# Attention phase of the graph kernel: the per-block destination one-hots, the first-edge row mask, and the hand-off of their shared broadcast buffer

A Trainium2 kernel in raw Bass, reviewed for correctness before it was run.

## The reference

~~~python
import numpy as np
import jax
import jax.numpy as jnp
def _softmax(x, axis=-1):
    return jax.nn.softmax(x, axis=axis)
def _gelu(x):
    return jax.nn.gelu(x, approximate=True)
def _silu(x):
    return jax.nn.silu(x)
def _sigmoid(x):
    return jax.nn.sigmoid(x)
def _layernorm(x, axis=-1, eps=1e-05):
    m = jnp.mean(x, axis=axis, keepdims=True)
    v = jnp.var(x, axis=axis, keepdims=True)
    return (x - m) / jnp.sqrt(v + eps)
def _scatter_add(tgt, idx, src, axis=0):
    return tgt.at[idx].add(src)
def _segment_sum(src, seg, n):
    return jax.ops.segment_sum(src, seg, n)
kernel_name = 'mk_gnn_ffn_d2_gnn_r8_3bb911'
def setup_inputs(seed: int=0):
    np.random.seed(seed)
    _w = jnp.asarray
    def _rec_inputs():
        import jax
        import jax.numpy as jnp
        _gk = jax.random.key(seed)
        x = -0.0002117 + 1 * jax.random.normal(jax.random.fold_in(_gk, 1), (12500, 256), jnp.float32)
        _s = jax.random.randint(jax.random.fold_in(_gk, 2), (100000,), 0, 12500, jnp.int32)
        _d = jax.random.randint(jax.random.fold_in(_gk, 3), (100000,), 0, 12500, jnp.int32)
        _loop = jnp.arange(12500, dtype=jnp.int32)
        src = jnp.concatenate([_s, _d, _loop])
        dst = jnp.concatenate([_d, _s, _loop])
        _o = jnp.argsort(dst, stable=True)
        src = src[_o]
        dst = dst[_o]
        edge_weight = jax.random.uniform(jax.random.fold_in(_gk, 13), (212500,), jnp.float32, 0.0, 0.999999)
        return (x, src, dst, edge_weight)
    x, src, dst, edge_weight = _rec_inputs()
    def _L0_gnn_setup():
        import jax, jax.numpy as jnp
        import numpy as np
        IN_C, HID_C, LAT_C = (256, 64, 32)
        def gcn_conv(x, src, dst, ew, W, b):
            N = x.shape[0]
            deg = jax.ops.segment_sum(ew, dst, num_segments=N)
            dis = jnp.where(deg > 0, jax.lax.rsqrt(jnp.maximum(deg, 1e-12)), 0.0)
            norm = dis[src] * ew * dis[dst]
            h = x @ W
            out = jax.ops.segment_sum(norm[:, None] * h[src], dst, num_segments=N)
            return out + b
        def add_self_loops(edge_index, edge_weight, N, dtype):
            loop = jnp.arange(N, dtype=edge_index.dtype)
            src = jnp.concatenate([edge_index[0], loop])
            dst = jnp.concatenate([edge_index[1], loop])
            ew = jnp.concatenate([edge_weight, jnp.ones((N,), dtype=dtype)])
            return (src, dst, ew)
        key = jax.random.key(seed)
        ks = jax.random.split(key, 12)
        N, E = (12500, 156250)
        x = jax.random.normal(ks[0], (N, IN_C), dtype=jnp.float32)
        edge_index = jax.random.randint(ks[1], (2, E), 0, N, dtype=jnp.int64)
        edge_weight = jax.random.uniform(ks[2], (E,), dtype=jnp.float32)
        s = 0.05
        return {'x': x, 'edge_index': edge_index, 'edge_weight': edge_weight, 'W1': jax.random.normal(ks[3], (IN_C, HID_C), jnp.float32) * s, 'b1': jnp.zeros((HID_C,), jnp.float32), 'W2': jax.random.normal(ks[4], (HID_C, LAT_C), jnp.float32) * s, 'b2': jnp.zeros((LAT_C,), jnp.float32), 'Wd1': jax.random.normal(ks[5], (LAT_C, HID_C), jnp.float32) * s, 'bd1': jnp.zeros((HID_C,), jnp.float32), 'Wd2': jax.random.normal(ks[6], (HID_C, IN_C), jnp.float32) * s, 'bd2': jnp.zeros((IN_C,), jnp.float32)}
    _L0_gnn_all = _L0_gnn_setup()
    _L0_gnn_in = {k: v for k, v in _L0_gnn_all.items() if k in ('W1', 'b1', 'W2', 'b2', 'Wd1', 'bd1', 'Wd2', 'bd2')}
    del _L0_gnn_all
    def _L0_ffn_setup():
        import jax, jax.numpy as jnp
        import numpy as np
        B, A = (512, 8)
        IN, OUT = (256, 256)
        SH1, SH2 = (256, 128)
        EH1, EH2 = (128, 64)
        E, TOPK = (4, 2)
        def _shared_mlp(x, W1, b1, W2, b2, W3, b3):
            h = jax.nn.relu(x @ W1 + b1)
            h = jax.nn.relu(h @ W2 + b2)
            return h @ W3 + b3
        def _experts_mlp(x, eW1, eb1, eW2, eb2, eW3, eb3):
            h = jax.nn.relu(jnp.einsum('baf,efh->ebah', x, eW1) + eb1[:, None, None, :])
            h = jax.nn.relu(jnp.einsum('ebah,ehg->ebag', h, eW2) + eb2[:, None, None, :])
            o = jnp.einsum('ebag,ego->ebao', h, eW3) + eb3[:, None, None, :]
            return jnp.moveaxis(o, 0, -1)
        key = jax.random.key(seed)
        ks = jax.random.split(key, 16)
        s = 0.05
        return {'x': jax.random.normal(ks[0], (B, A, IN), jnp.float32), 'sW1': jax.random.normal(ks[1], (IN, SH1), jnp.float32) * s, 'sb1': jnp.zeros((SH1,), jnp.float32), 'sW2': jax.random.normal(ks[2], (SH1, SH2), jnp.float32) * s, 'sb2': jnp.zeros((SH2,), jnp.float32), 'sW3': jax.random.normal(ks[3], (SH2, OUT), jnp.float32) * s, 'sb3': jnp.zeros((OUT,), jnp.float32), 'eW1': jax.random.normal(ks[4], (E, IN, EH1), jnp.float32) * s, 'eb1': jnp.zeros((E, EH1), jnp.float32), 'eW2': jax.random.normal(ks[5], (E, EH1, EH2), jnp.float32) * s, 'eb2': jnp.zeros((E, EH2), jnp.float32), 'eW3': jax.random.normal(ks[6], (E, EH2, OUT), jnp.float32) * s, 'eb3': jnp.zeros((E, OUT), jnp.float32), 'gW': jax.random.normal(ks[7], (IN, E), jnp.float32) * s, 'gb': jnp.zeros((E,), jnp.float32)}
    _L0_ffn_all = _L0_ffn_setup()
    _L0_ffn_in = {k: v for k, v in _L0_ffn_all.items() if k in ('sW1', 'sb1', 'sW2', 'sb2', 'sW3', 'sb3', 'eW1', 'eb1', 'eW2', 'eb2', 'eW3', 'eb3', 'gW', 'gb')}
    del _L0_ffn_all
    def _L1_gnn_setup():
        import jax, jax.numpy as jnp
        import numpy as np
        N, E, IN_DIM, H, D = (6250, 100000, 256, 8, 32)
        ALPHA = 0.2
        key = jax.random.key(seed)
        ks = jax.random.split(key, 6)
        feat = jax.random.normal(ks[0], (N, IN_DIM), dtype=jnp.float32)
        src = jax.random.randint(ks[1], (E,), 0, N, dtype=jnp.int32)
        dst = jax.random.randint(ks[2], (E,), 0, N, dtype=jnp.int32)
        W = jax.random.normal(ks[3], (IN_DIM, H * D), dtype=jnp.float32) * 0.05
        attn_l = jax.random.normal(ks[4], (H, D), dtype=jnp.float32)
        attn_r = jax.random.normal(ks[5], (H, D), dtype=jnp.float32)
        return {'feat': feat, 'src': src, 'dst': dst, 'W': W, 'attn_l': attn_l, 'attn_r': attn_r}
    _L1_gnn_all = _L1_gnn_setup()
    _L1_gnn_in = {k: v for k, v in _L1_gnn_all.items() if k in ('W', 'attn_l', 'attn_r')}
    del _L1_gnn_all
    def _L1_ffn_setup():
        import jax, jax.numpy as jnp
        import numpy as np
        B, S, D = (8, 512, 256)
        H = 4 * D
        CAPACITY = 0.5
        key = jax.random.key(seed)
        ks = jax.random.split(key, 6)
        x = jax.random.normal(ks[0], (B, S, D), dtype=jnp.float32)
        attention_mask = jnp.zeros((B, 1, 1, S), dtype=jnp.float32)
        wr = jax.random.normal(ks[1], (D, 1), dtype=jnp.float32) * 0.02
        br = jnp.zeros((1,), dtype=jnp.float32)
        w1 = jax.random.normal(ks[2], (D, H), dtype=jnp.float32) * 0.02
        b1 = jnp.zeros((H,), dtype=jnp.float32)
        w2 = jax.random.normal(ks[3], (H, D), dtype=jnp.float32) * 0.02
        b2 = jnp.zeros((D,), dtype=jnp.float32)
        return {'x': x, 'attention_mask': attention_mask, 'wr': wr, 'br': br, 'w1': w1, 'b1': b1, 'w2': w2, 'b2': b2}
    _L1_ffn_all = _L1_ffn_setup()
    _L1_ffn_in = {k: v for k, v in _L1_ffn_all.items() if k in ('attention_mask', 'wr', 'br', 'w1', 'b1', 'w2', 'b2')}
    del _L1_ffn_all
    return {'x': x, 'src': src, 'dst': dst, 'edge_weight': edge_weight, 'L0_gnn_W1': _L0_gnn_in['W1'], 'L0_gnn_b1': _L0_gnn_in['b1'], 'L0_gnn_W2': _L0_gnn_in['W2'], 'L0_gnn_b2': _L0_gnn_in['b2'], 'L0_gnn_Wd1': _L0_gnn_in['Wd1'], 'L0_gnn_bd1': _L0_gnn_in['bd1'], 'L0_gnn_Wd2': _L0_gnn_in['Wd2'], 'L0_gnn_bd2': _L0_gnn_in['bd2'], 'L0_ffn_sW1': _L0_ffn_in['sW1'], 'L0_ffn_sb1': _L0_ffn_in['sb1'], 'L0_ffn_sW2': _L0_ffn_in['sW2'], 'L0_ffn_sb2': _L0_ffn_in['sb2'], 'L0_ffn_sW3': _L0_ffn_in['sW3'], 'L0_ffn_sb3': _L0_ffn_in['sb3'], 'L0_ffn_eW1': _L0_ffn_in['eW1'], 'L0_ffn_eb1': _L0_ffn_in['eb1'], 'L0_ffn_eW2': _L0_ffn_in['eW2'], 'L0_ffn_eb2': _L0_ffn_in['eb2'], 'L0_ffn_eW3': _L0_ffn_in['eW3'], 'L0_ffn_eb3': _L0_ffn_in['eb3'], 'L0_ffn_gW': _L0_ffn_in['gW'], 'L0_ffn_gb': _L0_ffn_in['gb'], 'L1_gnn_W': _L1_gnn_in['W'], 'L1_gnn_attn_l': _L1_gnn_in['attn_l'], 'L1_gnn_attn_r': _L1_gnn_in['attn_r'], 'L1_ffn_attention_mask': _L1_ffn_in['attention_mask'], 'L1_ffn_wr': _L1_ffn_in['wr'], 'L1_ffn_br': _L1_ffn_in['br'], 'L1_ffn_w1': _L1_ffn_in['w1'], 'L1_ffn_b1': _L1_ffn_in['b1'], 'L1_ffn_w2': _L1_ffn_in['w2'], 'L1_ffn_b2': _L1_ffn_in['b2']}
def reference(x, src, dst, edge_weight, L0_gnn_W1, L0_gnn_b1, L0_gnn_W2, L0_gnn_b2, L0_gnn_Wd1, L0_gnn_bd1, L0_gnn_Wd2, L0_gnn_bd2, L0_ffn_sW1, L0_ffn_sb1, L0_ffn_sW2, L0_ffn_sb2, L0_ffn_sW3, L0_ffn_sb3, L0_ffn_eW1, L0_ffn_eb1, L0_ffn_eW2, L0_ffn_eb2, L0_ffn_eW3, L0_ffn_eb3, L0_ffn_gW, L0_ffn_gb, L1_gnn_W, L1_gnn_attn_l, L1_gnn_attn_r, L1_ffn_attention_mask, L1_ffn_wr, L1_ffn_br, L1_ffn_w1, L1_ffn_b1, L1_ffn_w2, L1_ffn_b2):
    import jax
    import jax.numpy as jnp
    def _L0_gnn_ref(x, edge_index, edge_weight, W1, b1, W2, b2, Wd1, bd1, Wd2, bd2):
        import jax, jax.numpy as jnp
        import numpy as np
        IN_C, HID_C, LAT_C = (256, 64, 32)
        def gcn_conv(x, src, dst, ew, W, b):
            N = x.shape[0]
            deg = jax.ops.segment_sum(ew, dst, num_segments=N)
            dis = jnp.where(deg > 0, jax.lax.rsqrt(jnp.maximum(deg, 1e-12)), 0.0)
            norm = dis[src] * ew * dis[dst]
            h = x @ W
            out = jax.ops.segment_sum(norm[:, None] * h[src], dst, num_segments=N)
            return out + b
        def add_self_loops(edge_index, edge_weight, N, dtype):
            loop = jnp.arange(N, dtype=edge_index.dtype)
            src = jnp.concatenate([edge_index[0], loop])
            dst = jnp.concatenate([edge_index[1], loop])
            ew = jnp.concatenate([edge_weight, jnp.ones((N,), dtype=dtype)])
            return (src, dst, ew)
        N = x.shape[0]
        src, dst, ew = add_self_loops(edge_index, edge_weight, N, x.dtype)
        h = jax.nn.relu(gcn_conv(x, src, dst, ew, W1, b1))
        z = jax.nn.relu(gcn_conv(h, src, dst, ew, W2, b2))
        d = jax.nn.relu(z @ Wd1 + bd1)
        x_hat = jax.nn.sigmoid(d @ Wd2 + bd2)
        return x_hat
    def _L0_ffn_ref(x, sW1, sb1, sW2, sb2, sW3, sb3, eW1, eb1, eW2, eb2, eW3, eb3, gW, gb):
        import jax, jax.numpy as jnp
        import numpy as np
        B, A = (512, 8)
        IN, OUT = (256, 256)
        SH1, SH2 = (256, 128)
        EH1, EH2 = (128, 64)
        E, TOPK = (4, 2)
        def _shared_mlp(x, W1, b1, W2, b2, W3, b3):
            h = jax.nn.relu(x @ W1 + b1)
            h = jax.nn.relu(h @ W2 + b2)
            return h @ W3 + b3
        def _experts_mlp(x, eW1, eb1, eW2, eb2, eW3, eb3):
            h = jax.nn.relu(jnp.einsum('baf,efh->ebah', x, eW1) + eb1[:, None, None, :])
            h = jax.nn.relu(jnp.einsum('ebah,ehg->ebag', h, eW2) + eb2[:, None, None, :])
            o = jnp.einsum('ebag,ego->ebao', h, eW3) + eb3[:, None, None, :]
            return jnp.moveaxis(o, 0, -1)
        all_out = _experts_mlp(x, eW1, eb1, eW2, eb2, eW3, eb3)
        shared = _shared_mlp(x, sW1, sb1, sW2, sb2, sW3, sb3)
        gates = jax.nn.softmax(x @ gW + gb, axis=-1)
        topv, topi = jax.lax.top_k(gates, TOPK)
        topw = jax.nn.softmax(topv, axis=-1)
        sel = jnp.take_along_axis(all_out, topi[:, :, None, :], axis=-1)
        gated = jnp.sum(sel * topw[:, :, None, :], axis=-1)
        return shared + gated
    def _L1_gnn_ref(feat, src, dst, W, attn_l, attn_r):
        import jax, jax.numpy as jnp
        import numpy as np
        N, E, IN_DIM, H, D = (6250, 100000, 256, 8, 32)
        ALPHA = 0.2
        n = feat.shape[0]
        ft = (feat @ W).reshape(n, H, D)
        a1 = jnp.einsum('nhd,hd->nh', ft, attn_l)
        a2 = jnp.einsum('nhd,hd->nh', ft, attn_r)
        e = jax.nn.leaky_relu(a1[src] + a2[dst], negative_slope=ALPHA)
        m = jax.ops.segment_max(e, dst, num_segments=n)
        ex = jnp.exp(e - m[dst])
        s = jax.ops.segment_sum(ex, dst, num_segments=n)
        alpha = ex / s[dst]
        msg = ft[src] * alpha[:, :, None]
        out = jax.ops.segment_sum(msg, dst, num_segments=n)
        return jax.nn.elu(out.reshape(n, H * D))
    def _L1_ffn_ref(x, attention_mask, wr, br, w1, b1, w2, b2):
        import jax, jax.numpy as jnp
        import numpy as np
        B, S, D = (8, 512, 256)
        H = 4 * D
        CAPACITY = 0.5
        b, s, d = x.shape
        weights = (jnp.einsum('bsd,do->bso', x, wr) + br)[..., 0]
        k = max(1, int(CAPACITY * s))
        kk = k - 1 if k > 1 else 1
        _, idx = jax.lax.top_k(weights, k)
        sel_idx = idx[:, :kk]
        sel = jnp.take_along_axis(x, sel_idx[:, :, None], axis=1)
        h = jax.nn.gelu(jnp.einsum('bkd,dh->bkh', sel, w1) + b1)
        y = jnp.einsum('bkh,hd->bkd', h, w2) + b2
        w_sel = jnp.take_along_axis(weights, sel_idx, axis=1)
        y = y * w_sel[..., None]
        batch_idx = jnp.arange(b)[:, None]
        processed = jnp.zeros_like(x).at[batch_idx, sel_idx].set(y)
        return processed + x
    edge_index = jnp.stack([src, dst])
    x = x + _L0_gnn_ref(_layernorm(x, axis=-1), edge_index, edge_weight, L0_gnn_W1, L0_gnn_b1, L0_gnn_W2, L0_gnn_b2, L0_gnn_Wd1, L0_gnn_bd1, L0_gnn_Wd2, L0_gnn_bd2)
    x = x + _L0_ffn_ref(_layernorm(x, axis=-1)[None], L0_ffn_sW1, L0_ffn_sb1, L0_ffn_sW2, L0_ffn_sb2, L0_ffn_sW3, L0_ffn_sb3, L0_ffn_eW1, L0_ffn_eb1, L0_ffn_eW2, L0_ffn_eb2, L0_ffn_eW3, L0_ffn_eb3, L0_ffn_gW, L0_ffn_gb)[0]
    x = x + _L1_gnn_ref(_layernorm(x, axis=-1), src, dst, L1_gnn_W, L1_gnn_attn_l, L1_gnn_attn_r)
    x = x + _L1_ffn_ref(_layernorm(x, axis=-1)[None], L1_ffn_attention_mask, L1_ffn_wr, L1_ffn_br, L1_ffn_w1, L1_ffn_b1, L1_ffn_w2, L1_ffn_b2)[0]
    return x
_drawn_inputs = setup_inputs
def setup_inputs(seed=0):
    import zlib
    import numpy as np
    out = dict(_drawn_inputs(seed))
    spreads = {'L0_gnn_b1': (0.0, 0.8),
     'L0_gnn_b2': (0.0, 0.8),
     'L0_gnn_bd1': (0.0, 0.704),
     'L0_gnn_bd2': (0.0, 0.293),
     'L0_ffn_sb1': (0.0, 0.35),
     'L0_ffn_sb2': (0.0, 0.1),
     'L0_ffn_sb3': (0.0, 0.1),
     'L0_ffn_eb1': (0.0, 0.8),
     'L0_ffn_eb2': (0.0, 0.425),
     'L0_ffn_eb3': (0.0, 0.1),
     'L0_ffn_gb': (0.0, 0.28),
     'L1_ffn_b1': (0.0, 0.8),
     'L1_ffn_b2': (0.0, 0.8)}
    factors = {'edge_weight': 8.0,
     'L0_gnn_W1': 8.0,
     'L0_gnn_W2': 8.0,
     'L0_gnn_Wd1': 8.0,
     'L0_gnn_Wd2': 4.907,
     'L1_ffn_wr': 4.503,
     'L1_ffn_w1': 5.56,
     'L1_ffn_w2': 5.192}
    for name, (base, spread) in spreads.items():
        noise = np.random.default_rng([zlib.crc32(name.encode()), seed]).standard_normal(out[name].shape)
        drawn = base * np.exp(spread * noise) if base else spread * noise
        out[name] = jnp.asarray(drawn.astype(out[name].dtype))
    for name, factor in factors.items():
        out[name] = (out[name] * factor).astype(out[name].dtype)
    return out
~~~

## The kernel before

This version failed with a data race:

~~~text
RaceCondition: Single-core race (core 0)
WRITE(att_bc) without proper synchronization with prior op READ(att_bc) which is DVE instruction #10599, but this WRITE is only synchronized with DVE instructions through #10598. The current op is SDMA packets on HWDGE queue of SP (qSPDynamicHW) engines 0,1,2,3,4,5,6,7,8,9,10,11,12,13,14,15 (#85 on engine 0).
Prior Instruction I-9391 : DVE TensorScalarPtr out=[dt.float32@att_other_set:[[3, 128], [1, 1]]] in=[dt.bfloat16@att_bc_set:[[2048, 128], [1, 1]], dt.float32@row_set:[[1, 128], [1, 1]]] op0=AluOpType.not_equal reverse0=False op1=AluOpType.bypass reverse1=False apply_transpose=False is_tensor_scalar_addr=False is_scalar_tensor_tensor=False is_tensor_tensor_scan=False negate_second_output=False  update:S[att_chain]++1
Current Instruction I-6684 :  SP DMACopy wait:S[att_t_ready]>=1 out=[dt.bfloat16@att_bc_set:[[2048, 128], [1, 2048]]] in=[dt.bfloat16@places_set+2048:[[0, 128], [1, 2048]]] queue=qSPDynamicHW mode=Copy oob_is_err=True cce_op=AluOpType.bypass single_packet=False ant_dge_precooked=True  update:S[att_bc_loaded]+=16
~~~

Parts that the change does not touch are left out, as marked.

~~~python
import numpy as np
import concourse.bass as bass
from concourse import mybir
from contextlib import ExitStack
F32, BF16, I32 = mybir.dt.float32, mybir.dt.bfloat16, mybir.dt.int32
ALU, ACT, AX = mybir.AluOpType, mybir.ActivationFunctionType, mybir.AxisListType
P = 128
N, D = 12500, 256
E = 212500
TILES = -(-E // P)
TB = -(-TILES // P)
GW = 4
WIN = -(-N // P)
GROUPS = -(-WIN // GW)
W = GROUPS * GW
NP = W * P
SECT = 8
UNROLL = 4 * SECT
BLOCKS = -(-(TILES + WIN - 1) // UNROLL)
STEPS = BLOCKS * UNROLL
QUAD = 4
WBITS = 7
assert W <= 1 << WBITS
SB = -(-STEPS // P)
SP = SB * P
assert (STEPS - 1) - (TILES - 1) < W
CH1, CH2 = 64, 32
HEADS, HD = 8, 32
HID = 4 * D
TOP = N // 2 - 1
RW = HEADS * (HD + 1) + HEADS
EPS = 1e-5
FAR = 1 << 20
NEG = -1e38
# ... lines 35 to 58 left out
class Phase:
# ... lines 60 to 68 left out
    def sb(self, name, shape, dt=F32):
        return self.stack.enter_context(self.nc.sbuf_tensor(f"{self.name}_{name}", shape, dt))
    def ps(self, name, shape, dt=F32):
        return self.stack.enter_context(self.nc.psum_tensor(f"{self.name}_{name}", shape, dt))
    def sem(self, name):
        self.sems.append(self.nc.alloc_semaphore(f"{self.name}_{name}"))
# ... lines 75 to 79 left out
def constants(nc, K):
    with Phase(nc, "const") as ph:
# ... lines 82 to 85 left out
        def _(pool):
# ... lines 87 to 89 left out
            pool.iota(K.real[:, :], [[P, W]], base=0, channel_multiplier=1,
                      allow_small_or_imprecise_dtypes=True).then_inc(made, 1)
            pool.iota(K.row[:, :], [[1, 1]], base=0, channel_multiplier=1,
                      allow_small_or_imprecise_dtypes=True).then_inc(made, 1)
            pool.wait_ge(made, 4)
            pool.affine_select(out=K.ident[:, :], in_=K.ident[:, :], compare_op=ALU.not_equal, fill=1.0, base=0,
                               pattern=[[-1, P]], channel_multiplier=1).then_inc(made, 1)
        @block.vector
# ... lines 98 to 103 left out
def schedule(nc, K, src, dst, ew):
    with Phase(nc, "sch") as ph:
# ... lines 106 to 121 left out
        CH = SP // 4
# ... lines 123 to 240 left out
def degrees(nc, K):
    U, NB = UNROLL // 2, 2 * BLOCKS
    with Phase(nc, "deg") as ph:
# ... lines 244 to 261 left out
        HALF = U // 2
# ... lines 263 to 359 left out
def load_x(nc, K, x):
    PIECE = 16
# ... lines 362 to 470 left out
def graph_sum(nc, K, name, table, acc, C):
    RING = 4
# ... lines 473 to 669 left out
FFN_RING = 9
def mixture(nc, K, a):
    NE, EH1, EH2, SH1, SH2 = 4, 128, 64, 256, 128
    PAIRS = NE * EH2 // P
    with Phase(nc, "moe") as ph:
# ... lines 675 to 704 left out
        S = {x: ph.sem(x) for x in names}
        block = ph.block()
        LOADS = 15
# ... lines 708 to 975 left out
def segment_flags(nc, K):
    with Phase(nc, "flag") as ph:
# ... lines 978 to 996 left out
        def _(dve):
            own = Own(dve, chain)
            own.did(dve.memset(flb[:, :, :], 0.0))
            dve.wait_ge(loaded, 48)
            own.then(dve.tensor_tensor(fl[:, :, :], ks[:, :, 1:P + 2], ks[:, :, 0:P + 1], ALU.not_equal))
            own.then(dve.tensor_scalar(fl[:, :, :], fl[:, :, :], NEG, None, ALU.mult))
            own.did(dve.tensor_copy(flb[:, :, 0:P + 1], fl[:, :, :]))
# ... lines 1004 to 1007 left out
def attention(nc, K):
    SEGS, SECTS = P // HEADS, 6
    NB, NQ, SLOTS = STEPS // SEGS, SEGS // QUAD, SECTS * SECT
    PERIOD, PARTS = 3, 3
    H1 = HD + 1
    SLOT = SEGS + 1
    WIDTH = HEADS * H1
    TURNS = NB // PERIOD
    assert PERIOD * SEGS == SLOTS and SEGS == 2 * SECT and (NB % PERIOD) * 2 < SECTS
    with Phase(nc, "att") as ph:
        idx = ph.sb("idx", [P, SLOTS], I32)
        rows = ph.sb("rows", [P, SLOTS, RW])
        sel = ph.sb("sel", [P, SEGS, P])
        bc = ph.sb("bc", [P, SEGS, P], BF16)
        sel_t = ph.sb("sel_t", [P, SEGS, P], BF16)
        a2b = ph.sb("a2b", [P, W, PARTS, HEADS], BF16)
        other = ph.sb("other", [P, PERIOD])
        a1 = ph.sb("a1", [P, SEGS, HEADS])
        a2 = ph.sb("a2", [P, P])
# ... lines 1027 to 1064 left out
        def _(sp):
            def places(n):
                sp.dma_start(bc[:, :, :].rearrange("p s e -> p (s e)"),
                             K.reld[ds(n * (SEGS * P), SEGS * P)].unsqueeze(0).to_broadcast([P, SEGS * P])
                             ).then_inc(bc_loaded, 16)
            def flags(n):
                sp.dma_start(fl[:, :], K.fld[ds(n * SEGS, SEGS), :].unsqueeze(1).to_broadcast([SEGS, HEADS, P + 2])
                             ).then_inc(fl_loaded, 16)
                for d in range(2):
                    sp.dma_start(th[0:1, d, :, 1 - d:SLOT - d],
                                 K.thd[d:d + 1, ds(n * SEGS, SEGS)].unsqueeze(1).to_broadcast([1, HEADS, SEGS])
                                 ).then_inc(th_loaded, 16)
            places(0)
            sp.wait_ge(set_up, 1)
            flags(0)
            sp.wait_ge(t_ready, 1)
            places(1)
            def body(turn, i, more):
                b = block_of(turn, i)
                if more:
                    sp.wait_ge(m_ready, b + 1)
                    flags(b + 1)
                    if not isinstance(b, int) or b + 2 < NB:
                        sp.wait_ge(t_ready, b + 2)
                        places(b + 2)
            blocks(sp, body)
        @block.gpsimd
        def _(pool):
            def section(turn, j):
                pool.wait_ge(idx_ready, turn * SECTS + j + 1)
                pool.sem_inc(taken, 1)
                for k in range(j * SECT, (j + 1) * SECT):
                    pool.indirect_dma_start(out=rows[:, k, :], out_offset=None, in_=K.ftd,
                                            in_offset=bass.IndirectOffsetOnAxis(ap=idx[:, k:k + 1], axis=0)
                                            ).then_inc(gathered[j], 16)
            with pool.Fori(0, STEPS // SLOTS) as turn:
                for j in range(SECTS):
                    section(turn, j)
            for j in range(STEPS % SLOTS // SECT):
                section(STEPS // SLOTS, j)
        @block.scalar
        def _(act):
            def take(section, j):
                act.activation(idx[:, j * SECT:(j + 1) * SECT], K.edges[:, 0, ds(section * SECT, SECT)], ACT.Copy
                               ).then_inc(idx_ready, 1)
            def attention_of(turn, i):
                for k in range(2):
                    j = 2 * i + k
                    act.wait_ge(gathered[j], turn * (SECT * 16) + SECT * 16)
                    ins = act.activation(a1[:, k * SECT:(k + 1) * SECT, :],
                                         rows[:, j * SECT:(j + 1) * SECT, HEADS * H1:RW], ACT.Copy)
                ins.then_inc(a1_ready, 1)
            def ends(n):
                act.wait_ge(row_done, n + 1)
                for d in range(2):
                    ins = act.activation(
                        rv[0:1, d, 0:HEADS * SLOT].rearrange("a (h s) -> a s h", s=SLOT)[:, 1 - d:SLOT - d, :],
                        pr[:, d, :].rearrange("a (s h) -> a s h", h=HEADS), ACT.Copy)
                ins.then_inc(row_kept, 1)
            def carries(n):
                act.wait_ge(row_scanned, n + 1)
                act.activation(rc[:, :, :, :],
                               ro[0:1, :, 1:HEADS * SLOT + 1].rearrange("a d (h s) -> a d s h", s=SLOT)[:, :, 0:SEGS, :],
                               ACT.Copy).then_inc(carry_kept, 1)
            def weights(n):
                act.wait_ge(d_ready, n + 1)
                act.activation(pe_row[:, :], df[0:1, P:P + HEADS], ACT.Exp)
                act.activation(pw, df[:, 0:P], ACT.Exp).then_inc(p_ready, 1)
            act.activation(count, K.iota[:, :], ACT.Copy).then_inc(counted, 1)
            for j in range(SECTS):
                take(j, j)
            attention_of(0, 0)
            ends(0)
            carries(0)
            weights(0)
            def body(turn, i, more):
                b = block_of(turn, i)
                n = b + 1
                def refill(k):
                    act.wait_ge(mm_done, b * SEGS + (k + 1) * SECT)
                    if not isinstance(turn, int) or 2 * b + k + SECTS < STEPS // SECT:
                        take(b * 2 + (k + SECTS), 2 * i + k)
                if more:
                    attention_of(*following(turn, i))
                refill(0)
                if more:
                    ends(n)
                    carries(n)
                    weights(n)
                refill(1)
            blocks(act, body)
        @block.tensor
        def _(pe):
            mm, turn_ = nc.tensor.matmul, nc.tensor.transpose
            def heads_turned(n):
                pe.wait_ge(a1_ready, n + 1)
                turn_(px, a1[:, :, :].rearrange("p s h -> p (s h)"), K.ident[:, :]).then_inc(x_turned, 1)
            def own_attention(n, q):
                at = [a2b[:, ds(w, 1), :, :].rearrange("p a c h -> p (a c h)")
                      for w in quad_windows(pe, K, n * NQ + q)]
                for a in at:
                    pe.lower_ap(a)
                if q == 0:
                    pe.wait_ge(t_ready, n + 1)
                    pe.wait_ge(a2_kept, n + 1)
                    gate(pe, passed)
                for k in range(QUAD):
                    s = q * QUAD + k
                    ins = mm(pa[:, s * PARTS * HEADS:(s + 1) * PARTS * HEADS], sel_t[:, s, :], at[k], start=True,
                             stop=True)
                if q == NQ - 1:
                    ins.then_inc(a_done, 1)
            def ends_turned(n):
                pe.wait_ge(local_done, n + 1)
                mm(pr[:, 0, :], mx[:, P - 1:P], K.ident[:, :], start=True, stop=True)
                mm(pr[:, 1, :], mx[:, 0:1], K.ident[:, :], start=True, stop=True).then_inc(row_done, 1)
            def carries_turned(n):
                pe.wait_ge(carry_kept, n + 1)
                for d in range(2):
                    ins = mm(pc[:, d:d + 1], rc[0:1, d, :, :].rearrange("a s h -> a (s h)"), K.ones[0:1, 0:1],
                             start=True, stop=True)
                ins.then_inc(col_done, 1)
            def maxima_turned(n):
                pe.wait_ge(m_ready, n + 1)
                turn_(pmx, mx[:, :], K.ident[:, :]).then_inc(m_turned, 1)
            def factor(n):
                pe.wait_ge(p_ready, n + 1)
                pe.wait_ge(sel_ready, n * NQ + 1)
                mm(pf, sel[0:1, 0, :], pe_row[:, :], start=True, stop=True).then_inc(f_done, 1)
            def sums(b, i, q, k0=0, k1=QUAD):
                if k0 == 0:
                    pe.wait_ge(weighed, b * NQ + q + 1)
                    pe.wait_ge(sel_ready, b * NQ + q + 1)
                for k in range(k0, k1):
                    s = q * QUAD + k
                    pe.wait_ge(added, b * SEGS + s + 1)
                    mm(pm[k][:, 0:WIDTH], sel[:, s, :], rows[:, slot(i, s), 0:WIDTH],
                       start=True, stop=True).then_inc(mm_done, 1)
            heads_turned(0)
            pe.wait_ge(split, 1)
            for q in range(NQ):
                own_attention(0, q)
            ends_turned(0)
            carries_turned(0)
            maxima_turned(0)
            def body(turn, i, more):
                b = block_of(turn, i)
                n = b + 1
                factor(b)
                sums(b, i, 0)
                sums(b, i, 1)
                if more:
                    heads_turned(n)
                    own_attention(n, 0)
                    own_attention(n, 1)
                    ends_turned(n)
                    own_attention(n, 2)
                    own_attention(n, 3)
                sums(b, i, 2)
                if more:
                    carries_turned(n)
                sums(b, i, 3, 0, 2)
                if more:
                    maxima_turned(n)
                sums(b, i, 3, 2, QUAD)
            blocks(pe, body)
        @block.vector
        def _(dve):
            own = Own(dve, chain)
            tt, scan = dve.tensor_tensor, dve.tensor_tensor_scan
            own.did(dve.memset(th[:, :, :, :], NEG))
            own.did(dve.memset(rv[:, :, :], NEG))
            own.then(dve.memset(uv[:, :, P:P + HEADS], 0.0))
            dve.sem_inc(set_up, 1)
            dve.sem_inc(added, QUAD)
            for c in range(PARTS):
                own.then(dve.tensor_copy(a2b[:, :, c, :], K.a2[:, :, :]))
                if c < PARTS - 1:
                    own.then(tt(K.a2[:, :, :], K.a2[:, :, :], a2b[:, :, c, :], ALU.subtract))
            dve.sem_inc(split, 1)
            dve.sem_inc(a2_kept, 1)
            dve.wait_ge(counted, 1)
            def hots(n, q):
                s, at = n * SEGS + q * QUAD, q * QUAD
                tt(sel[:, at:at + QUAD, :], count.unsqueeze(1).to_broadcast([P, QUAD, P]),
                   K.edges[:, 1, ds(s, QUAD)].unsqueeze(2).to_broadcast([P, QUAD, P]), ALU.is_equal
                   ).then_inc(sel_ready, 1)
            def local(n):
                dve.wait_ge(fl_loaded, n * 16 + 16)
                own.wait()
                dve.wait_ge(x_turned, n + 1)
                own.then(scan(my[:, :], fl[:, 0:P], px, NEG, ALU.add, ALU.max))
                scan(mx[:, ::-1], fl[:, P:0:-1], my[:, ::-1], NEG, ALU.add, ALU.max).then_inc(local_done, 1)
            def along(n):
                dve.wait_ge(th_loaded, n * 32 + 32)
                own.wait()
                dve.wait_ge(row_kept, n + 1)
                width = HEADS * SLOT
                flat = lambda d: th[0:1, d, :, :].rearrange("a h s -> a (h s)")
                own.did(scan(ro[0:1, 0, 1:width + 1], flat(0), rv[0:1, 0, 0:width], NEG, ALU.add, ALU.max))
                own.then(scan(ro[0:1, 1, 0:width][:, ::-1], flat(1)[:, ::-1], rv[0:1, 1, 0:width][:, ::-1], NEG,
                              ALU.add, ALU.max))
                dve.sem_inc(row_scanned, 1)
                by_head = lambda t: t.rearrange("a (h s) -> a h s", s=SLOT)
                own.did(dve.tensor_copy(by_head(rv[0:1, 0, 0:width])[:, :, 0], by_head(ro[0:1, 0, 1:width + 1])[:, :, SEGS]))
            def columns(n, i):
                dve.wait_ge(bc_loaded, n * 16 + 16)
                dve.tensor_scalar(sel_t[:, :, :], bc[:, :, :], K.row[:, 0:1], None, ALU.is_equal).then_inc(t_ready, 1)
                own.then(dve.tensor_scalar(other[:, i:i + 1], bc[:, 0, 0:1], K.row[:, 0:1], None, ALU.not_equal))
            def joined(n):
                dve.wait_ge(a_done, n + 1)
                own.then(dve.tensor_reduce(a2[:, :].rearrange("p (s h) -> p s h", h=HEADS),
                                           pa.rearrange("p (s c h) -> p s h c", c=PARTS, h=HEADS), AX.X, ALU.add))
                dve.sem_inc(a2_kept, 1)
            def whole(n):
                dve.wait_ge(col_done, n + 1)
                own.then(dve.tensor_copy(cc[:, :], pc))
                own.then(scan(my[:, :], fl[:, 0:P], mx[:, :], cc[:, 0:1], ALU.add, ALU.max))
                scan(mx[:, ::-1], fl[:, P:0:-1], my[:, ::-1], cc[:, 1:2], ALU.add, ALU.max).then_inc(m_ready, 1)
            def exponents(n):
                dve.wait_ge(m_turned, n + 1)
                own.wait()
                flat = a1[:, :, :].rearrange("p s h -> p (s h)")
                first, e = slice(0, HEADS), slice(P, P + HEADS)
                own.did(tt(uv[0:1, 0, e], rc[0:1, 0, 0, :], pmx[0:1, first], ALU.min))
                own.did(tt(uv[:, 0, 0:P], flat, a2[:, :], ALU.add))
                own.did(tt(uv[:, 1, 0:P], pmx, a2[:, :], ALU.add))
                own.did(tt(uv[0:1, 1, e], pmx[0:1, first], a2[0:1, first], ALU.add))
                own.wait(back=3)
                own.then(tt(uv[0:1, 0, e], uv[0:1, 0, e], a2[0:1, first], ALU.add))
                own.then(dve.scalar_tensor_tensor(out=uv[:, :, :], in0=uv[:, :, :], scalar=0.2, in1=uv[:, :, :],
                                                  op0=ALU.mult, op1=ALU.max))
                tt(df[:, :], uv[:, 0, :], uv[:, 1, :], ALU.subtract).then_inc(d_ready, 1)
            def weigh(b, i, q):
                if q == 0:
                    dve.wait_ge(p_ready, b + 1)
                s0 = slot(i, q * QUAD)
                r = rows[:, s0:s0 + QUAD, 0:WIDTH].rearrange("p s (h d) -> p s h d", d=H1)
                p = pw[:, q * QUAD * HEADS:(q + 1) * QUAD * HEADS].rearrange("p (s h) -> p s h", h=HEADS)
                tt(r, r, p.unsqueeze(3).to_broadcast([P, QUAD, HEADS, H1]), ALU.mult).then_inc(weighed, 1)
            flat_acc = K.acc[:, :, :, :].rearrange("p w h d -> p (w h d)")
            def places(b, q):
                ws = quad_windows(dve, K, b * NQ + q)
                at = [flat_acc[:, ds(w * WIDTH, WIDTH)] for w in ws]
                counts = [b * SEGS + (q * QUAD + QUAD + k) for k in range(QUAD)]
                for a in at:
                    dve.lower_ap(a)
                for c in counts:
                    dve.compute_val(c)
                return at, counts
            def rescale(b, i, where):
                at, order = where
                a = at[0].rearrange("p (h d) -> p h d", d=H1)
                dve.wait_ge(f_done, b + 1)
                dve.wait_ge(added, order[0])
                own.then(dve.scalar_tensor_tensor(out=a, in0=pf.unsqueeze(2).to_broadcast([P, HEADS, H1]),
                                                  scalar=other[:, i:i + 1], in1=a, op0=ALU.add, op1=ALU.mult))
            def add(b, q, where, k0=0, k1=QUAD):
                at, order = where
                for k in range(k0, k1):
                    dve.wait_ge(added, order[k])
                    dve.wait_ge(mm_done, order[k] - (QUAD - 1))
                    tt(at[k], at[k], pm[k][:, 0:WIDTH], ALU.add).then_inc(added, 1)
            PER = 1 + 3 + 1 + 2 + 6 + 1 + 1
            own.did(dve.memset(K.acc[:, :, :, :], 0.0))
            first = own.k
            columns(0, 0)
            for q in range(NQ):
                hots(0, q)
            local(0)
            along(0)
            joined(0)
            whole(0)
            exponents(0)
            weigh(0, 0, 0)
            columns(1, 1)
            assert own.k - first == PER
            start = own.start()
            def body(turn, i, more):
                b = block_of(turn, i)
                n, ni = b + 1, (i + 1) % PERIOD
                own.turn(start, b, PER)
                weigh(b, i, 1)
                where = places(b, 0)
                rescale(b, i, where)
                add(b, 0, where)
                weigh(b, i, 2)
                if more:
                    hots(n, 0)
                where = places(b, 1)
                add(b, 1, where)
                if more:
                    local(n)
                weigh(b, i, 3)
                if more:
                    hots(n, 1)
                    along(n)
                    joined(n)
                where = places(b, 2)
                add(b, 2, where)
                if more:
                    hots(n, 2)
                    whole(n)
                where = places(b, 3)
                add(b, 3, where, 0, 2)
                if more:
                    exponents(n)
                    weigh(n, ni, 0)
                add(b, 3, where, 2, QUAD)
                if more:
                    hots(n, 3)
                    if not isinstance(b, int) or b + 2 < NB:
                        columns(b + 2, (i + 2) % PERIOD)
                        assert own.k == PER
            blocks(dve, body)
def attended(nc, K):
    K.x = K.acc[:, :, :, :].rearrange("p w h d -> p w (h d)")[:, :, 0:D]
    with Phase(nc, "elu") as ph:
        xg = [ph.sb(f"xg{i}", [P, GW, D]) for i in range(2)]
        o = ph.sb("o", [P, GW, D])
        m = ph.sb("m", [P, GW, D])
        e = ph.sb("e", [P, GW, D])
        den = ph.sb("den", [P, GW, HEADS])
        st = ph.sb("st", [P, GW, 8])
        loaded = [ph.sem(f"loaded{i}") for i in range(2)]
        chain, low_ready, exped, used, passed = (ph.sem(x) for x in ("chain", "low_ready", "exped", "used", "passed"))
        block = ph.block()
        @block.sync
        def _(sp):
            sp.sem_inc(used, 2)
            def body(g, h):
                sp.wait_ge(used, g + 1)
                sp.dma_start(xg[h][:, :, :], K.xd[slice_rows(g), :].rearrange("(w p) c -> p w c", p=P)
                             ).then_inc(loaded[h], 16)
            over_groups(sp, body)
        @block.vector
        def _(dve):
            own = Own(dve, chain)
            def body(g, h):
                own.turn(0, g, 5 + 2 * GW + 1)
                a = K.acc[:, ds(g * GW, GW), :, :]
                heads = o[:, :, :].rearrange("p w (h d) -> p w h d", d=HD)
                x = K.x[:, ds(g * GW, GW), :]
                own.then(dve.tensor_scalar(den[:, :, :], a[:, :, :, HD], 0.5, None, ALU.max))
                own.then(dve.reciprocal(den[:, :, :], den[:, :, :]))
                own.then(dve.tensor_tensor(heads, a[:, :, :, 0:HD], den[:, :, :].unsqueeze(3).to_broadcast([P, GW, HEADS, HD]),
                                           ALU.mult))
                dve.tensor_scalar(m[:, :, :], o[:, :, :], 0.0, None, ALU.min).then_inc(low_ready, 1)
                dve.wait_ge(exped, g + 1)
                own.then(dve.scalar_tensor_tensor(out=o[:, :, :], in0=o[:, :, :], scalar=0.0, in1=e[:, :, :], op0=ALU.max, op1=ALU.add))
                dve.wait_ge(loaded[h], (g - h) * 8 + 16)
                own.then(dve.scalar_tensor_tensor(out=x, in0=o[:, :, :], scalar=-1.0, in1=xg[h][:, :, :], op0=ALU.add,
                                                  op1=ALU.add))
                dve.sem_inc(used, 1)
                stats_of(dve, own, K, st, x, g * GW, GW, passed)
            over_groups(dve, body)
        @block.scalar
        def _(act):
            def body(g, h):
                act.wait_ge(low_ready, g + 1)
                act.activation(e[:, :, :], m[:, :, :], ACT.Exp).then_inc(exped, 1)
            over_groups(act, body)
    rstd_of(nc, K)
def choose(nc, K, wr, br):
    BITS = 16
    with Phase(nc, "top") as ph:
        xn = [ph.sb(f"xn{i}", [P, GW, D]) for i in range(2)]
        junk = ph.sb("junk", [P, GW, D])
        wrt, brt = ph.sb("wrt", [P, D]), ph.sb("brt", [P, 1])
        dots = ph.sb("dots", [P, GW])
        wv = ph.sb("wv", [P, W])
        kb, sg, half = (ph.sb(x, [P, W], I32) for x in ("kb", "sg", "half"))
        up, low = ph.sb("up", [P, W]), ph.sb("low", [P, W])
        hit, sure, tie, rank, ones = (ph.sb(x, [P, W]) for x in ("hit", "sure", "tie", "rank", "ones"))
        cur, cand, cnt, step, left = (ph.sb(x, [P, 1]) for x in ("cur", "cand", "cnt", "step", "left"))
        lower = ph.sb("lower", [P, P])
        ptot, ptie = ph.ps("ptot", [P, 1]), ph.ps("ptie", [P, 2, W])
        loaded, normed, read, chain, counted, total, lower_ready = (
            ph.sem(x) for x in ("loaded", "normed", "read", "chain", "counted", "total", "lower_ready"))
        block = ph.block()
        COUNTS = 2 * BITS + 2
        @block.sync
        def _(sp):
            sp.dma_start(wrt[:, :], wr.rearrange("c a -> a c").to_broadcast([P, D])).then_inc(loaded, 16)
            sp.dma_start(brt[:, :], br.unsqueeze(0).to_broadcast([P, 1])).then_inc(loaded, 16)
        @block.gpsimd
        def _(pool):
            pool.memset(lower[:, :], 1.0).then_inc(lower_ready, 1)
            pool.wait_ge(lower_ready, 1)
            pool.affine_select(out=lower[:, :], in_=lower[:, :], compare_op=ALU.is_gt, fill=0.0, base=0,
                               pattern=[[1, P]], channel_multiplier=-1).then_inc(lower_ready, 1)
        @block.scalar
        def _(act):
            act.sem_inc(read, 2)
            def body(g, h):
                act.wait_ge(read, g + 1)
                normal(act, K, xn[h], g, normed)
            over_groups(act, body)
        @block.tensor
        def _(pe):
            for r in range(COUNTS):
                pe.wait_ge(counted, r + 1)
                nc.tensor.matmul(ptot[:, :], K.ones[:, :], cnt[:, :], start=True, stop=True).then_inc(total, 1)
            pe.wait_ge(counted, COUNTS + 1)
            pe.wait_ge(lower_ready, 2)
            nc.tensor.matmul(ptie[:, 0, :], lower[:, :], tie[:, :], start=True, stop=True)
            nc.tensor.matmul(ptie[:, 1, :], K.ones[:, :], tie[:, :], start=True, stop=True).then_inc(total, 1)
        @block.vector
        def _(dve):
# ... lines 1474 to 1537 left out
def feed_forward(nc, K, w1, b1, w2, b2, out):
    M = HID // P
    RING = 4
# ... lines 1541 to 1643 left out
def build(nc, a, out, until=None, dump=None):
    K = Kept()
    with ExitStack() as stack:
        stack.enter_context(nc.allow_non_contiguous_dma(reason="biases over partitions, a few hundred elements"))
        def sb(name, shape, dt=F32):
            return stack.enter_context(nc.sbuf_tensor(name, shape, dt))
        def dram(name, shape, dt=F32):
            return nc.dram_tensor(name, shape, dt, kind="Internal").ap()
# ... lines 1652 to 1661 left out
        K.onesb, K.iotab = sb("onesb", [P, P], BF16), sb("iotab", [P, P], BF16)
        K.real, K.row = sb("real", [P, W]), sb("row", [P, 1])
        K.sw = sb("sw", [P, W])
        K.iotaw = K.iota[:, 0:W]
# ... lines 1666 to 1672 left out
        with ExitStack() as stack2:
            K.ew = stack2.enter_context(nc.sbuf_tensor("edge_w", [P, SP], F32))
# ... lines 1675 to 1677 left out
            K.x = stack2.enter_context(nc.sbuf_tensor("x_rows", [P, W, D], F32))
            load_x(nc, K, a["x"])
            K.acc2 = stack2.enter_context(nc.sbuf_tensor("acc2", [P, W, CH2], F32))
            with nc.sbuf_tensor("acc1", [P, W, CH1], F32) as acc1:
# ... lines 1682 to 1699 left out
        with nc.sbuf_tensor("sums", [P, W, HEADS, HD + 1], F32) as acc:
# ... lines 1701 to 1711 left out
def kernel(**inputs):
# ... lines 1713 to 1716 left out
    aps = {name: nc.dram_tensor(name, v.shape, mybir.dt.from_np(v.dtype), kind="ExternalInput").ap()
           for name, v in arrays.items()}
    out = nc.dram_tensor("out", (N, D), F32, kind="ExternalOutput").ap()
# ... lines 1720 to 1722 left out
~~~

## The change

For each block of 16 steps, `columns` compares the broadcast destination positions in `bc` with the partition number. This gives the bf16 one-hots `sel_t`, which fetch each edge's destination score, and the mask `other`, which marks the rows that `rescale` must leave unscaled. The change computes `other` first, counted on the vector chain, and then `sel_t`, whose completion raises `t_ready`. The increment that frees `bc` for the next block's load then sits on the last instruction that reads `bc`.

~~~diff
--- before.py
+++ after.py
@@ -1268,10 +1268,10 @@
                 by_head = lambda t: t.rearrange("a (h s) -> a h s", s=SLOT)
                 own.did(dve.tensor_copy(by_head(rv[0:1, 0, 0:width])[:, :, 0], by_head(ro[0:1, 0, 1:width + 1])[:, :, SEGS]))
             def columns(n, i):
                 dve.wait_ge(bc_loaded, n * 16 + 16)
+                own.did(dve.tensor_scalar(other[:, i:i + 1], bc[:, 0, 0:1], K.row[:, 0:1], None, ALU.not_equal))
                 dve.tensor_scalar(sel_t[:, :, :], bc[:, :, :], K.row[:, 0:1], None, ALU.is_equal).then_inc(t_ready, 1)
-                own.then(dve.tensor_scalar(other[:, i:i + 1], bc[:, 0, 0:1], K.row[:, 0:1], None, ALU.not_equal))
             def joined(n):
                 dve.wait_ge(a_done, n + 1)
                 own.then(dve.tensor_reduce(a2[:, :].rearrange("p (s h) -> p s h", h=HEADS),
                                            pa.rearrange("p (s c h) -> p s h c", c=PARTS, h=HEADS), AX.X, ALU.add))
~~~

## The check

The check is the build for the chip, then a run in the instruction-level simulator with its race detector on. The run must end, and the outputs must be finite and agree with the reference within bounds. The ways it can end:

A. it passes
B. a data race: two accesses to the same memory (SBUF, PSUM or DRAM) that nothing orders, a PSUM bank conflict among them
C. a semaphore race: a wait that different increments can meet, or an increment or clear that is not ordered with a wait and can change what the wait sees
D. deadlock or hang: instructions wait on each other for ever, whether the build finds the cycle, the simulator stops, or the run times out
E. NaN or inf turns up in an output or on the way
F. wrong values: finite, but they differ from the reference by more than the check allows
G. a read of memory that was never written or still holds another tile's data, or an access out of bounds
H. the build refuses the kernel: no space, an operand or instruction that the hardware rules do not allow, or a check of the builder such as low-precision accumulation
I. the chip stops the program with an error

## The review, before the run

**The reported race.** `places(n)` overwrites the single `bc` after `t_ready >= n`. Both readers are now at or before the instruction that increments `t_ready`. The earlier message counted synchronisation "through #10598", so a wait on a later DVE instruction covers earlier ones. The Trainium skill's TensorE page also calls the VectorE queue strict FIFO. This race is closed.

**`own.did` in place of `own.then`.** `other[:, i]` is written in `columns(b + 2)` and read in `rescale(b + 2)`, with a whole body of chain waits between. In the prologue, `own.wait()` in `local(0)` covers `columns(0, 0)`. The first `rescale` waits past `columns(1, 1)` before block 1 reads its mask. Slot reuse every three blocks follows a waited `rescale`. Safe.

**Other buffers.**
- `sel_t`: `joined(b + 1)` waits `a_done` before `columns(b + 2)` rewrites it. Safe.
- `pa`: guarded by `a2_kept`, one initial increment plus one per `joined`. Safe.
- `fl`, `th`: reloaded only after `m_ready >= b + 1`, when `whole(b)` is finished. Safe.
- `a1`, `df`, `pw`, `pe_row`: ordered through `d_ready`, `p_ready` and `f_done`. Safe.
- `sel`: each `hots(n, q)` follows the `add(b, q)` that waited for that quad's matmuls. Safe.
- `pm[k]`: `added >= b * SEGS + s + 1` with a head start of 4 is exactly the add of step s-4. Safe.
- `rows`, `idx`: refilled after `mm_done`; gathers are awaited at full multiples of 128. Block 106 prefetches sections 218 and 219, the last that the gathers use. This is in bounds if `K.edges` has `SP` = 1792 columns, as its sizing suggests.
- The PSUM views `px`, `pmx`, `pr`, `pc`, `pf` are declared in omitted lines, so their bank sharing stays open.

**Chain counts over every trip.** STEPS = 1760, so NB = 110, TURNS = 36, and blocks 105 to 109 form the integer tail. A full body makes 1 (`rescale`) + 1 + 3 + 1 + 2 + 6 (`local` to `exponents`) + 1 (`columns`) = 15 = `PER` increments.

Block 108 has `more` true, so it runs everything up to `exponents`. The guard `if not isinstance(b, int) or b + 2 < NB` is false because 108 + 2 = 110. It skips `columns` and makes only 14 increments. The check `assert own.k == PER` sits inside the same guard and cannot see this.

Block 109 then calls `own.turn(start, b, PER)`. `Own` is not shown. The assertion in the loop implies that `turn` zeroes `k`, and the arguments suggest a base of `start + b * PER`.

On that reading the base is start + 1635. The chain stands at start + 108·15 + 14 = start + 1634. `rescale(109)` raises it to start + 1635, but its `own.then` waits for base + 1 = start + 1636. No later instruction can supply the missing increment before that wait, so DVE stops. The last adds never run and the phase cannot finish.

Swapping the two instructions leaves this count as it was. The earlier run stopped at `places(1)`, long before the tail, and so says nothing about it. Only special handling of integer trips inside `Own.turn` would avoid the stall.

**Earlier waits.** PE, ACT, Pool and SP waits within a full body resolve in order. `places(b + 2)` needs `columns(b + 1)` from the previous body, and `flags(b + 1)` needs `whole(b)`, also earlier. No cycle appears before the tail.

**Numerics.** The rescale factor is `pf + other`: the exponential on the first edge's row and 1 elsewhere. Padding gives 0 + 1. The three bf16 parts of `a2` preserve fp32 accuracy. No fault found.

Least trusted place: `own.turn(start, b, PER)` in block 109, after a block that skipped `columns`.

A 0.23, B 0.08, C 0.02, D 0.58, E 0.02, F 0.04, G 0.01, H 0.01, I 0.01

Forecast: D.

## The result

The version deadlocked.

~~~text
DeadlockException: Deadlock detected!
simulate(): machine quiescent with 21 timeline(s) still parked — deadlock:
  core 0 I-11661: parked on SemWait { wait: SyncWait { sync_type: semaphore, id: 130, ant_name: Some("att_chain"), wait_mode: sem_ge_imm, wait_value: Some(1660), wait_reg: None }, receive_overhead_ns: 11 }
  core 0 I-11842: parked on SemWait { wait: SyncWait { sync_type: semaphore, id: 97, ant_name: Some("barrier_Pool_Activation_PE_DVE_SP_release"), wait_mode: sem_ge_imm, wait_value: Some(1), wait_reg: None }, receive_overhead_ns: 0 }
  core 0 I-11844: parked on SemWait { wait: SyncWait { sync_type: semaphore, id: 96, ant_name: Some("barrier_Pool_Activation_PE_DVE_SP_gather"), wait_mode: sem_ge_imm, wait_value: Some(4), wait_reg: None }, receive_overhead_ns: 8 }
  core 0 I-7302: parked on SemWait { wait: SyncWait { sync_type: semaphore, id: 110, ant_name: Some("att_mm_done"), wait_mode: sem_ge_imm, wait_value: Some(1752), wait_reg: None }, receive_overhead_ns: 4 }
  core 0 I-9340: parked on DeviceAcquire { device: Engine { engine: PE, component: WAIT_STAGE }, role: OTHER, parts: DeviceParts { mask: 65535, mode: 0 } }
  core 0 I-9340: parked on SemWait { wait: SyncWait { sync_type: semaphore, id: 111, ant_name: Some("att_added"), wait_mode: sem_ge_imm, wait_value: Some(1749), wait_reg: None }, receive_overhead_ns: 29 }
  core 0 I-9342: parked on DeviceAcquire { device: Engine { engine: PE, component: WAIT_STAGE }, role: OTHER, parts: DeviceParts { mask: 65535, mode: 0 } }
  core 0 I-9344: parked on DeviceAcquire { device: Engine { engine: PE, component: WAIT_STAGE }, role: OTHER, parts: DeviceParts { mask: 65535, mode: 0 } }
  core 0 I-9346: parked on DeviceAcquire { device: Engine { engine: PE, component: WAIT_STAGE }, role: OTHER, parts: DeviceParts { mask: 65535, mode: 0 } }
  core 0 I-9349: parked on DeviceAcquire { device: Engine { engine: PE, component: WAIT_STAGE }, role: OTHER, parts: DeviceParts { mask: 65535, mode: 0 } }
  The program has branches, so an instruction said to be still to come may never run.
  Core 0: DVE is stuck at I-11661 (EventSemaphore, just before kernel.py:1327): att_chain (Sem130) is 1659 and must be >= 1660. Everything found on this core that adds to it has run; DVE I-11658 (TensorScalarPtr, kernel.py:1320) is the last in program order.
  Core 0: ACT is stuck at I-7302 (EventSemaphore, just after kernel.py:1132): att_mm_done (Sem110) is 1748 and must be >= 1752. PE I-9340 (Matmult, kernel.py:1201) would add 1, but PE is stuck at it; 11 more instructions would add to it.
[cut]
~~~

## The repair

A later version passed the same check. Against the failing version:

~~~diff
--- before.py
+++ after.py
@@ -1263,19 +1263,19 @@
                 flat = lambda d: th[0:1, d, :, :].rearrange("a h s -> a (h s)")
                 own.did(scan(ro[0:1, 0, 1:width + 1], flat(0), rv[0:1, 0, 0:width], NEG, ALU.add, ALU.max))
                 own.then(scan(ro[0:1, 1, 0:width][:, ::-1], flat(1)[:, ::-1], rv[0:1, 1, 0:width][:, ::-1], NEG,
                               ALU.add, ALU.max))
                 dve.sem_inc(row_scanned, 1)
                 by_head = lambda t: t.rearrange("a (h s) -> a h s", s=SLOT)
                 own.did(dve.tensor_copy(by_head(rv[0:1, 0, 0:width])[:, :, 0], by_head(ro[0:1, 0, 1:width + 1])[:, :, SEGS]))
             def columns(n, i):
                 dve.wait_ge(bc_loaded, n * 16 + 16)
-                own.did(dve.tensor_scalar(other[:, i:i + 1], bc[:, 0, 0:1], K.row[:, 0:1], None, ALU.not_equal))
+                dve.tensor_scalar(other[:, i:i + 1], bc[:, 0, 0:1], K.row[:, 0:1], None, ALU.not_equal)
                 dve.tensor_scalar(sel_t[:, :, :], bc[:, :, :], K.row[:, 0:1], None, ALU.is_equal).then_inc(t_ready, 1)
             def joined(n):
                 dve.wait_ge(a_done, n + 1)
                 own.then(dve.tensor_reduce(a2[:, :].rearrange("p (s h) -> p s h", h=HEADS),
                                            pa.rearrange("p (s c h) -> p s h c", c=PARTS, h=HEADS), AX.X, ALU.add))
                 dve.sem_inc(a2_kept, 1)
             def whole(n):
                 dve.wait_ge(col_done, n + 1)
                 own.then(dve.tensor_copy(cc[:, :], pc))
@@ -1309,42 +1309,43 @@
                 counts = [b * SEGS + (q * QUAD + QUAD + k) for k in range(QUAD)]
                 for a in at:
                     dve.lower_ap(a)
                 for c in counts:
                     dve.compute_val(c)
                 return at, counts
             def rescale(b, i, where):
                 at, order = where
                 a = at[0].rearrange("p (h d) -> p h d", d=H1)
+                dve.wait_ge(t_ready, b + 1)
                 dve.wait_ge(f_done, b + 1)
                 dve.wait_ge(added, order[0])
                 own.then(dve.scalar_tensor_tensor(out=a, in0=pf.unsqueeze(2).to_broadcast([P, HEADS, H1]),
                                                   scalar=other[:, i:i + 1], in1=a, op0=ALU.add, op1=ALU.mult))
             def add(b, q, where, k0=0, k1=QUAD):
                 at, order = where
                 for k in range(k0, k1):
                     dve.wait_ge(added, order[k])
                     dve.wait_ge(mm_done, order[k] - (QUAD - 1))
                     tt(at[k], at[k], pm[k][:, 0:WIDTH], ALU.add).then_inc(added, 1)
-            PER = 1 + 3 + 1 + 2 + 6 + 1 + 1
+            PER = 1 + 3 + 1 + 2 + 6 + 1
             own.did(dve.memset(K.acc[:, :, :, :], 0.0))
             first = own.k
             columns(0, 0)
             for q in range(NQ):
                 hots(0, q)
             local(0)
             along(0)
             joined(0)
             whole(0)
             exponents(0)
             weigh(0, 0, 0)
             columns(1, 1)
-            assert own.k - first == PER
+            assert own.k - first == PER - 1
             start = own.start()
             def body(turn, i, more):
                 b = block_of(turn, i)
                 n, ni = b + 1, (i + 1) % PERIOD
                 own.turn(start, b, PER)
                 weigh(b, i, 1)
                 where = places(b, 0)
                 rescale(b, i, where)
                 add(b, 0, where)
@@ -1369,19 +1370,19 @@
                 add(b, 3, where, 0, 2)
                 if more:
                     exponents(n)
                     weigh(n, ni, 0)
                 add(b, 3, where, 2, QUAD)
                 if more:
                     hots(n, 3)
                     if not isinstance(b, int) or b + 2 < NB:
                         columns(b + 2, (i + 2) % PERIOD)
-                        assert own.k == PER
+                    assert own.k == PER
             blocks(dve, body)
 def attended(nc, K):
     K.x = K.acc[:, :, :, :].rearrange("p w h d -> p w (h d)")[:, :, 0:D]
     with Phase(nc, "elu") as ph:
         xg = [ph.sb(f"xg{i}", [P, GW, D]) for i in range(2)]
         o = ph.sb("o", [P, GW, D])
         m = ph.sb("m", [P, GW, D])
         e = ph.sb("e", [P, GW, D])
         den = ph.sb("den", [P, GW, HEADS])
~~~

## Which parts matter

Each of these was run through the same check:

- the repair without its part at lines 1318 to 1318 (from `dve.wait_ge(f_done, b + 1)`) of the failing version: passed the check
- the repair without its part at lines 1378 to 1378 (from `assert own.k == PER`) of the failing version: passed the check
- only the part of the repair at lines 1272 to 1272 (from `own.did(dve.tensor_scalar(other[:, i:i + 1], bc[:, 0, 0:1], K.row[:, 0`) of the failing version: was refused by the build ("AssertionError:  /   line 1720, in kernel: build(nc, aps, out) /   line 1702, in build: attention(nc, K)")
- only the part of the repair at lines 1328 to 1328 (from `PER = 1 + 3 + 1 + 2 + 6 + 1 + 1`) of the failing version: was refused by the build ("AssertionError:  /   line 1720, in kernel: build(nc, aps, out) /   line 1702, in build: attention(nc, K)")
- only the part of the repair at lines 1341 to 1341 (from `assert own.k - first == PER`) of the failing version: was refused by the build ("AssertionError:  /   line 1720, in kernel: build(nc, aps, out) /   line 1702, in build: attention(nc, K)")
- only the part of the repair at lines 1378 to 1378 (from `assert own.k == PER`) of the failing version: was refused by the build ("AssertionError:  /   line 1231, in attention: @block.vector /   line 1379, in _: blocks(dve, body)")

## Why

**The fault.** The chain count assumes 15 increments of `att_chain` per block, and one block makes 14. The lines are these:

- `PER = 1 + 3 + 1 + 2 + 6 + 1 + 1`
- the counted mask in `columns`, `own.did(dve.tensor_scalar(other[:, i:i + 1], ...`
- its guard, `if not isinstance(b, int) or b + 2 < NB:`
- the base that each block takes, `own.turn(start, b, PER)`

STEPS is 1760, so `NB` is 110. `TURNS` is 36 and `PERIOD` is 3, and blocks 0 to 104 run in the loop, which makes `TURNS` - 1 turns. Blocks 105 to 109 are the integer tail. In block 108, `b + 2 < NB` is 110 < 110, so `columns` is skipped, and `assert own.k == PER` is skipped with it.

**The arithmetic.** Before the loop the chain takes 3 increments from the memsets of `th`, `rv` and `uv`. It takes 5 from the split of `K.a2`, 1 from the memset of `K.acc`, and 15 from the prologue blocks. `start` is therefore 24.

Blocks 0 to 107 bring it to 24 + 108·15 = 1644. Block 108 adds 14, giving 1658. `rescale(109)` adds one, giving 1659.

The base of block 109 is 24 + 109·15 = 1659, so the wait in the `own.then` of `rescale` asks for 1660. The tool reports `att_chain (Sem130) is 1659 and must be >= 1660`, and names the `rescale` instruction at line 1320 as the last that adds. `more` is false in block 109, so nothing later adds either.

**Who waits for whom.** On DVE the order in block 109 is `rescale`, its chain wait, then `add(109, 0)`. DVE stops at the wait, so those adds never run.

On PE, `sums(109, i, 0)` has run, which puts `mm_done` at 1748. Step 4 of the block waits for `added` ≥ 1744 + 4 + 1 = 1749, and the first of those adds would supply it. On ACT, `refill(0)` waits for `mm_done` ≥ 1744 + 8 = 1752. PE and ACT wait for DVE, and DVE waits for an increment that no instruction makes. It is a short count, not a cycle.

**Where it came from.** The change did not create it. `own.then` and `own.did` each count once here, so the earlier version had the same shortfall. It stopped at the race on `att_bc` first.

**The repair.** Three edits cure it as a unit:

- The mask at line 1272 loses its count.
- `PER` drops to 14.
- The prologue assertion becomes `PER - 1`, since the prologue now makes 1 + 3 + 1 + 2 + 6 = 13.

The guarded `columns` then adds nothing to the chain, so block 108 and the loop blocks agree on 14. Each of the three alone was refused by an assertion during the build. The count is made right, not silenced.

The added `dve.wait_ge(t_ready, b + 1)` has no part in this: the repair without it passed. Moving `assert own.k == PER` out of the guard cures nothing either, since the repair without that move passed. Alone on the failing version, the move made the build stop with an AssertionError under `blocks(dve, body)`, as a count of 14 against 15 would. It is a guard against recurrence.

**Not settled.** The three edits without both of the other two parts were not run. `Own` and `blocks` are among the lines left out; the base of `start + b * PER` and the split into loop and integer tail are inferred, though 1659 and 1660 match the base exactly.

## On a chip

A chip would be expected to hang as well, since no instruction in the program makes the increment that DVE waits for. The Trainium skill's "Debugging Trainium Hangs" lists unsatisfiable semaphore waits as a cause of kernel hangs, and says an execute that outlives its limit comes back as `NRT_TIMEOUT` or as status 1204. No chip run is shown.

## The review in hindsight

The forecast was right in letter, place and mechanism. The deciding step was the recount of the tail: "Block 108 has `more` true, so it runs everything up to `exponents`", with the guard false because 108 + 2 = 110. It then noticed that the assertion "sits inside the same guard and cannot see this". The run bore this out: DVE stopped after `rescale` in block 109, one short.

The review also kept the earlier failure apart from this one. It saw that the swap closes the race on `bc`, that it leaves the count alone, and that the earlier run had stopped long before the tail. Its finding that the counted `other` is safe was not contradicted: the run reached `rescale(109)`, and the message shown reports no race. The repair, where the mask is off the chain, passed without the added `t_ready` wait too; there `joined` waits for `a_done`, which PE raises after its own wait on `t_ready`.

One figure was left symbolic. `start` can be counted from printed lines as 3 + 5 + 1 + 15 = 24, which turns "start + 1635" and "start + 1636" into 1659 and 1660. Part of the doubt was fair, because `Own` is left out.

## What to carry to other kernels

Where waits use a base of trip number times a fixed count, recount the increments of every trip that skips work, above all the last two or three of a pipelined loop. Where a later wait counts past it from such a base, an increment inside a conditional must be matched on the other path or kept off the counter, and the assertion on the count belongs outside that conditional. An increment taken off the counter no longer orders its result, so check what else does. A version that stopped early on a race has proved nothing about its tail, so a cure for that race calls for tracing the rest of the program afresh.
